# S4D token mixing, rotary attention and a ternary-weight feed-forward block

A Trainium2 kernel in raw Bass, and a series of changes to it. Each change is traced through the code, then its result is given.

`program` runs four phases in order, all but `ffn_weight_phase` working on one resident SBUF tensor `X` of 16 batches, and all sharing one PSUM tensor `ps` of 8 banks: `s4d_phase`, `attention_phase`, `ffn_weight_phase` and `ffn_phase`. Inside each phase every engine has its own instruction stream in an `nc.Block()`, and counted semaphores such as `a_stat`, `f_sc` or `f_v` are what order one engine against another. The attention phase normalises each batch with `bn_stats` and `bn_aggr` on the vector engine and takes the power -0.5 on the pool engine. The feed-forward phase walks 32 tiles, two per batch: it quantises by adding 1536 into fp16, transposes on the tensor engine, subtracts 1536 on the way out of PSUM, and multiplies by ternary weights in four chunks of 512 columns. Buffers with two slots, such as `gate` and `sq`, are reused under waits whose thresholds grow with the tile index `T`.

## The inputs

The reference program's inputs, by name, type and shape:

~~~text
x: float32 [16, 256, 64, 2]
L0_tok_log_dt: float32 [256]
L0_tok_log_w_real: float32 [256, 64]
L0_tok_w_imag: float32 [256, 64]
L0_attn_ln_w: float32 [512]
L0_attn_ln_b: float32 [512]
L0_attn_W_in: float32 [512, 1536]
L0_attn_W_out: float32 [512, 512]
L0_ffn_w1: float32 [2048, 512]
L0_ffn_g1: float32 [512]
L0_ffn_w2: float32 [2048, 512]
L0_ffn_g2: float32 [512]
L0_ffn_w3: float32 [512, 2048]
L0_ffn_g3: float32 [2048]
~~~

## The kernel

This version passes the check below. Parts that the changes do not touch are left out, as marked.

~~~python
from contextlib import ExitStack
import numpy as np
import concourse.bass as bass
from concourse import mybir
F32 = mybir.dt.float32
F16 = mybir.dt.float16
I32 = mybir.dt.int32
ALU = mybir.AluOpType
ACT = mybir.ActivationFunctionType
AX = mybir.AxisListType
P = 128
B, S, D = 16, 256, 512
N = 64
HEADS, DH = 16, 32
HID = 2048
KD = D // P
LB = 8
LA = D // LB
MAGIC = 1.5 * 2.0 ** 23
TWO_PI = 2.0 * np.pi
LN_EPS = 1e-5
def shape_constants():
# ... lines 23 to 67 left out
def s4d_phase(nc, ps, X, mats, io):
    HC = 8
    STEPS = S // HC
    POOL_T = 1
    with ExitStack() as ctx:
        def sb(name, shape, dt=F32):
            return ctx.enter_context(nc.sbuf_tensor(name, shape, dt))
        def sem(name):
            return ctx.enter_context(nc.semaphore(name))
# ... lines 77 to 83 left out
        O = X[:].rearrange("p c t l -> p (c t l)").rearrange("p (c b g) -> p c b g", c=B, b=LB)
# ... lines 85 to 88 left out
        with ExitStack() as pre:
            def tmp(name, shape, dt=F32):
                return pre.enter_context(nc.sbuf_tensor(name, shape, dt))
# ... lines 92 to 104 left out
            SMALL_ANGLE = 23
            TABLE0 = SMALL_ANGLE + 19
            TABLE_OPS = 4
            with nc.Block() as block:
                @block.sync
                def _(sp):
                    sp.dma_start(mats[:], io["c_mats"]).then_inc(s_load, 16)
                    for hb in range(2):
                        sp.dma_start(wraw[:, 0, hb, :], io["L0_tok_w_imag"][hb * P:(hb + 1) * P, :]).then_inc(s_load, 16)
                        sp.dma_start(wraw[:, 1, hb, :], io["L0_tok_log_w_real"][hb * P:(hb + 1) * P, :]).then_inc(s_load, 16)
                    sp.dma_start(lg[:, 0, :], io["L0_tok_log_dt"].rearrange("(o h) -> o h", o=1).broadcast_to([P, S])).then_inc(s_load, 16)
                    sp.dma_start(steps[:], io["c_steps"]).then_inc(s_load, 16)
                    sp.dma_start(cols[:], io["c_cols"]).then_inc(s_load, 16)
                    for q in range(4):
                        sp.dma_start(craw[:, 4 * q:4 * q + 4, :, :],
                                     io["x"][4 * q:4 * q + 4].rearrange("c (k p) n r -> p c k (n r)", p=P)).then_inc(s_lc, 16)
# ... lines 121 to 150 left out
                def _(act):
                    act.wait_ge(s_wT, 1)
                    act.copy(wi[:], ps[:, 0, 0:S]).then_inc(s_act, 1)
                    act.copy(lg[:, 1, :], ps[:, 1, 0:S]).then_inc(s_act, 1)
                    for j in range(8):
                        c4, hb = j // 2, j % 2
                        act.wait_ge(s_pe, j + 1)
                        act.copy(ca[:, hb * P:(hb + 1) * P, 4 * c4:4 * c4 + 4].rearrange("p h c -> p c h"),
                                 ps[:, 2 + j % 4, :].rearrange("p (c h) -> p c h", c=4)).then_inc(s_ev, 1)
                    for j in range(8):
                        act.wait_ge(s_pe, 9 + j)
                        act.copy(cb[:].rearrange("p h c -> p (h c)")[:, j * 512:(j + 1) * 512], ps[:, 2 + j % 4, :]).then_inc(s_ev, 1)
                    act.wait_ge(s_dve, SMALL_ANGLE)
                    act.activation(sm[3][:], sm[1][:], ACT.Sin).then_inc(s_act, 1)
                    act.activation(sm[4][:], sm[1][:], ACT.Sin, scale=0.5).then_inc(s_act, 1)
                    act.activation(sm[5][:], sm[2][:], ACT.Tanh, scale=0.5).then_inc(s_act, 1)
                    for s in range(3):
                        act.wait_ge(s_dve, TABLE0 + TABLE_OPS * s + 4)
                        act.activation(km[:], km[:], ACT.Sin, scale=-TWO_PI * (1 - 2.0 ** -22), bias=cols[:, 1:2]).then_inc(s_act, 1)
                        act.activation(dc[:], dc[:], ACT.Exp).then_inc(s_act, 1)
                        dsts = [[u2], [v1, v2], [ge1, ge2]][s]
                        first = [0, 1, 3][s]
                        for n, dst in enumerate(dsts):
                            for j in range(4):
                                act.wait_ge(s_pe, 17 + 4 * (first + n) + j)
                                act.copy(dst[:].rearrange("p h l -> p (h l)")[:, j * 512:(j + 1) * 512], ps[:, 2 + j, :]).then_inc(s_ev, 1)
                @block.vector
                def _(dve):
                    ch = Chain(dve, s_dve)
                    L = ch.link
# ... lines 181 to 251 left out
        with ExitStack() as mn:
            def tmp(name, shape, dt=F32):
                return mn.enter_context(nc.sbuf_tensor(name, shape, dt))
# ... lines 255 to 263 left out
                def _(dve):
                    def step(i, k, warm):
                        h = bass.ds(i * HC, HC)
                        n = i + 1
                        if warm:
                            dve.wait_ge(s_mm, i - 1)
                        dve.tensor_tensor(rr[:, k].rearrange("p h (a c) -> p h a c", a=8), u1[:, h, :].unsqueeze(3).to_broadcast([P, HC, 8, 8]),
                                          v1[:, h, :].unsqueeze(2).to_broadcast([P, HC, 8, 8]), ALU.mult).then_inc(s_ra, 1)
                        dve.tensor_tensor(t1[:, k], ca[:, h, :].unsqueeze(3).to_broadcast([P, HC, B, LB]),
                                          ge1[:, h, :].unsqueeze(2).to_broadcast([P, HC, B, LB]), ALU.mult).then_inc(s_t1, 1)
                        dve.wait_ge(s_ra, n)
                        dve.wait_ge(s_rb, n)
                        dve.tensor_tensor(rr[:, k], rr[:, k], ra[:, k], ALU.add).then_inc(s_rr, 1)
                    step(0, 0, False)
                    step(1, 1, False)
                    with dve.Fori(1, STEPS // 2) as j:
                        step(2 * j, 0, True)
                        step(2 * j + 1, 1, True)
                @block.gpsimd
                def _(pool):
                    def step(i, k, warm):
                        h = bass.ds(i * HC, HC)
                        if warm:
                            pool.wait_ge(s_rr, i - 1)
                        pool.tensor_tensor(ra[:, k].rearrange("p h (a c) -> p h a c", a=8), u2[:, h, :].unsqueeze(3).to_broadcast([P, HC, 8, 8]),
                                           v2[:, h, :].unsqueeze(2).to_broadcast([P, HC, 8, 8]), ALU.mult).then_inc(s_rb, 1)
                        if warm:
                            pool.wait_ge(s_mm, i - 1)
                        pool.tensor_tensor(t2[:, k], cb[:, h, :].unsqueeze(3).to_broadcast([P, HC, B, LB]),
                                           ge2[:, h, :].unsqueeze(2).to_broadcast([P, HC, B, LB]), ALU.mult).then_inc(s_t2, 1)
                    step(0, 0, False)
                    step(1, 1, False)
                    with pool.Fori(1, STEPS // 2) as j:
                        step(2 * j, 0, True)
                        step(2 * j + 1, 1, True)
# ... lines 299 to 327 left out
                def _(act):
                    def step(i, k):
                        act.wait_ge(s_mm, i + 1)
                        act.copy(O[:, :, :, bass.ds(i * (HC // 2), HC // 2)].rearrange("p c b g -> p g c b"),
                                 ps[:, k, :].rearrange("p (g c b) -> p g c b", g=HC // 2, c=B)).then_inc(s_out, 1)
                    with act.Fori(0, STEPS // 2) as j:
                        step(2 * j, 0)
                        step(2 * j + 1, 1)
                    act.wait_ge(s_out, STEPS)
                    for c in range(B):
                        act.wait_ge(s_tp, 2 * c + 2)
                        for q in range(2):
                            bank = 2 + (2 * c + q) % 6
                            act.copy(X[:, c, :, 256 * q:256 * q + 256].rearrange("p t (b a) -> p b t a", b=4),
                                     ps[:, bank, :].rearrange("p (b t a) -> p b t a", b=4, t=2)).then_inc(s_x, 1)
# ... lines 343 to 346 left out
def attention_weights(nc, ps, io, wi_hi, wi_lo, wo_hi, wo_lo, bias, unq, uno):
    with ExitStack() as ctx:
        def sb(name, shape, dt=F32):
            return ctx.enter_context(nc.sbuf_tensor(name, shape, dt))
        def sem(name):
            return ctx.enter_context(nc.semaphore(name))
# ... lines 353 to 369 left out
        with nc.Block() as block:
            @block.sync
            def _(sp):
                sp.dma_start(wi[:], io["L0_attn_W_in"].rearrange("(k p) f -> p k f", p=P)).then_inc(w_loaded, 16)
                sp.dma_start(wo[:], io["L0_attn_W_out"].rearrange("(k p) f -> p k f", p=P)).then_inc(w_loaded, 16)
                with nc.allow_non_contiguous_dma("512 scalars to partitions"):
                    sp.dma_start(lnw[:], io["L0_attn_ln_w"].rearrange("(k p) -> p k", p=P)).then_inc(w_loaded, 16)
                    sp.dma_start(lnb[:], io["L0_attn_ln_b"].rearrange("(k p) -> p k", p=P)).then_inc(w_loaded, 16)
            @block.tensor
            def _(pe):
                pe.wait_ge(w_bias_cols, KD)
                for n in range(3):
                    for k in range(KD):
                        ins = pe.matmul(ps[:, n, :], lnb_b[:, k, :], wi[:, k, n * D:(n + 1) * D], start=(k == 0), stop=(k == KD - 1))
                ins.then_inc(w_bias_done, 1)
            @block.gpsimd
            def _(pool):
                pool.wait_ge(w_max, 1)
                pool.partition_all_reduce(amx[:], mx[:], P, bass.bass_isa.ReduceOp.max).then_inc(w_all, 1)
            @block.scalar
            def _(act):
                act.wait_ge(w_scaled, 1)
                for k in range(KD):
                    act.wait_ge(w_scaled, 1 + 2 * k)
                    act.copy(wi_hi[:, k, :], wi[:, k, :]).then_inc(w_hi, 1)
                    act.wait_ge(w_scaled, 2 + 2 * k)
                    act.copy(wo_hi[:, k, :], wo[:, k, :]).then_inc(w_hi, 1)
            @block.vector
            def _(dve):
                ch = Chain(dve, w_chain)
                L = ch.link
# ... lines 401 to 433 left out
def attention_phase(nc, ps, X, mats, io):
    SCALE = 1.0 / float(np.sqrt(DH))
    ROT = DH // 2
    KM = 96
    with ExitStack() as ctx:
        def sb(name, shape, dt=F32):
            return ctx.enter_context(nc.sbuf_tensor(name, shape, dt))
        def sem(name):
            return ctx.enter_context(nc.semaphore(name))
        wi_hi, wi_lo = sb("wi_hi", [P, KD, 3 * D], F16), sb("wi_lo", [P, KD, 3 * D], F16)
        wo_hi, wo_lo = sb("wo_hi", [P, KD, D], F16), sb("wo_lo", [P, KD, D], F16)
        bias = sb("qkv_bias", [P, 3, D])
        unq, uno = sb("unq", [P, 1]), sb("uno", [P, 1])
        attention_weights(nc, ps, io, wi_hi, wi_lo, wo_hi, wo_lo, bias, unq[:], uno[:])
        rope = sb("rope", [P, 3, 2, ROT // 2])
        ident16 = sb("ident16", [P, P], F16)
        ones = sb("ones", [P, DH])
        half = sb("minus_half", [P, 2])
        xh = sb("xh", [P, 2, D])
        xT_hi, xT_lo = sb("xT_hi", [P, KD, S], F16), sb("xT_lo", [P, KD, S], F16)
        qk = sb("qk", [P, 2, 2, D])
        ro1, ro2 = sb("ro1", [P, 2, 2 * HEADS, ROT // 2, 2]), sb("ro2", [P, 2, 2 * HEADS, ROT // 2, 2])
        V = sb("V", [P, 2, D])
        qs = sb("qs", [P, 2, HEADS, 3, DH], F16)
        ks = sb("ks", [P, 2, HEADS, 3, DH], F16)
        QT, KT = sb("QT", [P, HEADS, S], F16), sb("KT", [P, HEADS, S], F16)
        mneg = sb("mneg", [P, 2, HEADS], F16)
        mrow = sb("mrow", [P, S], F16)
        PT = sb("PT", [P, 4, 2, 2, S])
# ... lines 463 to 468 left out
        PAIRS = [slice(0, 2), slice(2, 4)]
# ... lines 470 to 487 left out
        PER = 18
# ... lines 489 to 499 left out
        class First:
            def of(self, name, t):
                return RING0 + t, t, 0
        def bank16(bank):
            return ps[:, bank, :].bitcast(F16)
        def run(eng, it):
# ... lines 506 to 511 left out
        with nc.Block() as block:
            @block.sync
            def _(sp):
                sp.dma_start(rope[:], io["c_rope"]).then_inc(a_const, 16)
                sp.dma_start(ident16[:], io["c_ident16"]).then_inc(a_const, 16)
                sp.dma_start(KT[KM:KM + HEADS, :, :], io["c_onehot"]).then_inc(a_const, 16)
            @block.gpsimd
            def _(pool):
                pool.memset(ones[:], 1.0).then_inc(a_set, 1)
                pool.memset(half[:], -0.5).then_inc(a_set, 1)
                pool.wait_ge(a_set, 2)
                pool.wait_ge(a_stat, 5)
                pool.tensor_tensor(rs1[:], ve1[:], half[:], ALU.pow).then_inc(a_pow1, 1)
                def it(c, cur, nxt, nn, prev):
                    if nxt:
                        for t in range(2):
                            pool.wait_ge(a_hi, 4 * (c + 1) + 2 * t + 1)
                            pool.tensor_copy(qs[:, t, :, 2, :], qs[:, t, :, 0, :]).then_inc(a_dup, 1)
                            pool.wait_ge(a_hi, 4 * (c + 1) + 2 * t + 2)
                            pool.tensor_copy(ks[:, t, :, 1, :], ks[:, t, :, 0, :]).then_inc(a_dup, 1)
                    if nn:
                        pool.wait_ge(a_stat, 5 * (c + 3))
                        pool.tensor_tensor(rs1[:], ve1[:], half[:], ALU.pow).then_inc(a_pow1, 1)
                    if cur:
                        pool.wait_ge(a_stat2, 5 * (c + 1))
                        pool.tensor_tensor(rs2[:], ve2[:], half[:], ALU.pow).then_inc(a_pow2, 1)
                run(pool, it)
            @block.tensor
            def _(pe):
                pe.wait_ge(a_const, 3 * 16)
                pe.wait_ge(a_set, 2)
# ... lines 543 to 566 left out
                def it(c, cur, nxt, nn, prev):
# ... lines 568 to 623 left out
                    def stacks(t):
                        pe.wait_ge(a_lo, 4 * (c + 1) + 2 * t + 2)
                        pe.wait_ge(a_dup, 4 * (c + 1) + 2 * t + 2)
                        for i in range(4):
                            bank, s, m = r.of("T", 4 * t + i)
# ... lines 629 to 654 left out
            def _(act):
# ... lines 656 to 660 left out
                def it(c, cur, nxt, nn, prev):
                    r = Ring(c, cur, nxt, nn)
                    def high(t):
                        act.wait_ge(a_rope, 8 * (c + 1) + 4 * t + 4)
                        act.copy(qs[:, t, :, 0, :], qk[:, t, 0, :].rearrange("p (h d) -> p h d", h=HEADS)).then_inc(a_hi, 1)
                        act.copy(ks[:, t, :, 0, :], qk[:, t, 1, :].rearrange("p (h d) -> p h d", h=HEADS)).then_inc(a_hi, 1)
                    def exps(g):
                        for pr in range(2):
# ... lines 669 to 677 left out
                    def stacks_out(t):
                        for i in range(4):
# ... lines 680 to 682 left out
                            act.copy(dst[0:KM, 8 * (i % 2):8 * (i % 2) + 8, t * P:(t + 1) * P],
                                     bank16(bank)[0:KM, :].rearrange("p (h q) -> p h q", h=8)).then_inc(ring_free[s], 1)
                    if cur:
                        exps(0)
# ... lines 687 to 706 left out
                x_hi(First(), 0)
                run(act, it)
            @block.vector
            def _(dve):
                tt, ts, stt = dve.tensor_tensor, dve.tensor_scalar, dve.scalar_tensor_tensor
                def normalise(b):
                    n = 5 * b
                    if not isinstance(b, int) or b:
                        dve.wait_ge(a_xh, 2 * b)
                    for t in range(2):
                        dve.bn_stats(st1[:, t, :], X[:, b, t, :]).then_inc(a_stat, 1)
                    for t in range(2):
                        dve.wait_ge(a_stat, n + 1 + t)
                        dve.bn_aggr(mv1[:, t, :], st1[:, t, :]).then_inc(a_stat, 1)
                    dve.wait_ge(a_stat, n + 4)
                    ts(ve1[:], mv1[:, :, 1], LN_EPS, None, ALU.add).then_inc(a_stat, 1)
                def normalised(b):
                    dve.wait_ge(a_pow1, b + 1)
                    ts(rx1[:], rs1[:], 256.0, None, ALU.mult).then_inc(a_rx, 1)
                    dve.wait_ge(a_rx, b + 1)
                    for t in range(2):
                        ts(xh[:, t, :], X[:, b, t, :], mv1[:, t, 0:1], rx1[:, t:t + 1], ALU.subtract, ALU.mult).then_inc(a_xh, 1)
# ... lines 729 to 734 left out
                def it(c, cur, nxt, nn, prev):
# ... lines 736 to 746 left out
                    def rotate(t):
# ... lines 748 to 753 left out
                        def table(k):
                            return rope[:, k, t, :].unsqueeze(1).to_broadcast([P, 2 * HEADS, ROT // 2])
                        tt(o1, rot, table(0).unsqueeze(3).to_broadcast([P, 2 * HEADS, ROT // 2, 2]), ALU.mult).then_inc(a_rope, 1)
                        tt(o2[:, :, :, 0], rot[:, :, :, 1], table(1), ALU.mult).then_inc(a_rope, 1)
                        tt(o2[:, :, :, 1], rot[:, :, :, 0], table(2), ALU.mult).then_inc(a_rope, 1)
                        dve.wait_ge(a_rope, n + 3)
                        tt(rot, o1, o2, ALU.add).then_inc(a_rope, 1)
                    def low(t):
                        for q, (dst, part) in enumerate(((qs, 1), (ks, 2))):
                            dve.wait_ge(a_hi, 4 * (c + 1) + 2 * t + q + 1)
# ... lines 764 to 781 left out
                    if cur:
                        dve.wait_ge(a_mT, c + 1)
                        dve.tensor_copy(mrow[KM:KM + HEADS, :], bank16(CTX0 + 1)[KM:KM + HEADS, 0:S]).then_inc(a_m1, 1)
                        dve.wait_ge(a_m1, c + 1)
                        dve.tensor_copy(QT[KM:KM + HEADS, :, :], mrow[KM:KM + HEADS, :].unsqueeze(1).to_broadcast([HEADS, HEADS, S])).then_inc(a_mrow, 1)
                    if nxt:
                        rotate(0)
# ... lines 789 to 810 left out
                            bank, s, m = r.of("V", t)
                            dve.wait_ge(ring_full[s], m + 1)
                            stt(out=V[:, t, :], in0=ps[:, bank, :], scalar=2.0 ** -16, in1=bias[:, 2, :], op0=ALU.mult, op1=ALU.add).then_inc(ring_free[s], 1)
                    if nn:
                        x_lo(r, c + 2)
                    if cur:
                        n = 5 * c
                        for t in range(2):
                            bank, s, m = r.of("O", t)
                            dve.wait_ge(ring_full[s], m + 1)
                            stt(out=z[:, t, :], in0=ps[:, bank, :], scalar=uno[:, 0:1], in1=X[:, c, t, :], op0=ALU.mult, op1=ALU.add).then_inc(ring_free[s], 1)
                        for t in range(2):
                            bank, s, m = r.of("O", t)
                            dve.wait_ge(ring_free[s], m + 1)
                            dve.bn_stats(st2[:, t, :], z[:, t, :]).then_inc(a_stat2, 1)
                        for t in range(2):
                            dve.wait_ge(a_stat2, n + 1 + t)
                            dve.bn_aggr(mv2[:, t, :], st2[:, t, :]).then_inc(a_stat2, 1)
                        dve.wait_ge(a_stat2, n + 4)
                        ts(ve2[:], mv2[:, :, 1], LN_EPS / 4, None, ALU.add).then_inc(a_stat2, 1)
                def second_norm(b):
                    dve.wait_ge(a_pow2, b + 1)
                    for t in range(2):
                        ts(X[:, b, t, :], z[:, t, :], mv2[:, t, 0:1], rs2[:, t:t + 1], ALU.subtract, ALU.mult).then_inc(a_h, 1)
                    dve.wait_ge(a_h, 2 * b + 2)
# ... lines 836 to 840 left out
def ffn_weight_phase(nc, ps, mats, io, w1T, w2T, w3T, atanh):
    PIECE, PIECES = 1024, HID * D // P // 1024
    HALVINGS = 3
    with ExitStack() as ctx:
        def sb(name, shape, dt=F32):
            return ctx.enter_context(nc.sbuf_tensor(name, shape, dt))
        def sem(name):
            return ctx.enter_context(nc.semaphore(name))
# ... lines 849 to 859 left out
        g_tanh, g_tern, g_T, g_Tv, g_Ta, g_half, g_sqrt = (sem(n) for n in ("g_tanh", "g_tern", "g_T", "g_Tv", "g_Ta", "g_half", "g_sqrt"))
        def bank16(bank):
            return ps[:, bank, :].bitcast(F16)
        def out_of(w, i):
# ... lines 864 to 866 left out
        with nc.Block() as block:
            @block.sync
            def _(sp):
                sp.dma_start(ident16[:], io["c_ident16"]).then_inc(g_id, 16)
                for w, name in enumerate(("L0_ffn_w1", "L0_ffn_w2", "L0_ffn_w3")):
                    if w == 2:
                        sp.wait_ge(g_tern, PIECES)
                    sp.dma_start(raw[:, w % 2, :].rearrange("p (j d) -> p j d", j=16 if w < 2 else 4),
                                 io[name].rearrange("(j p) d -> p j d", p=P)).then_inc(g_load[w], 16)
            @block.gpsimd
            def _(pool):
                pool.memset(ones[:], 1.0).then_inc(g_ones, 1)
            @block.tensor
            def _(pe):
                pe.wait_ge(g_ones, 1)
                pe.wait_ge(g_id, 16)
                for w in range(3):
                    pe.wait_ge(g_sum, w + 1)
                    pe.matmul(ps[:, 0, w:w + 1], ones[:], rs[:, w:w + 1], start=True, stop=True).then_inc(g_tot, 1)
                    for i in range(8):
                        pe.wait_ge(g_tern, PIECES * w + (PIECES if w == 2 else PIECES // 2 * (i // KD + 1)))
                        n = 8 * w + i
                        if n >= 4:
                            pe.wait_ge((g_Tv, g_Ta)[n % 2], (n - 4) // 2 + 1)
                        for b in range(8):
                            if w < 2:
                                at = (8 * (i // KD) + b) * D + (i % KD) * P
                            else:
                                at = (b % 4) * HID + (2 * i + b // 4) * P
                            ins = pe.transpose(bank16(2 + n % 4)[:, b * P:(b + 1) * P], tern[:, at:at + P], ident16[:])
                        ins.then_inc(g_T, 1)
            @block.scalar
            def _(act):
                for w in range(3):
                    act.wait_ge(g_inv, w + 1)
                    for i in range(PIECES):
                        cols = slice(i * PIECE, (i + 1) * PIECE)
                        act.activation(raw[:, w % 2, cols], raw[:, w % 2, cols], ACT.Tanh, scale=inv[:, w:w + 1]).then_inc(g_tanh, 1)
                    for i in range(1, 8, 2):
                        act.wait_ge(g_T, 8 * w + i + 1)
                        act.copy(out_of(w, i), bank16(2 + i % 4)[:, :]).then_inc(g_Ta, 1)
                for r in range(HALVINGS):
                    act.wait_ge(g_half, r + 1)
                    act.activation(a[1][:], a[0][:], ACT.Sqrt).then_inc(g_sqrt, 1)
            @block.vector
            def _(dve):
                ch = Chain(dve, g_chain)
                L = ch.link
# ... lines 915 to 923 left out
                for w in range(3):
                    total(w)
                    for i in range(PIECES):
                        cols = slice(i * PIECE, (i + 1) * PIECE)
                        dve.wait_ge(g_tanh, PIECES * w + i + 1)
                        if w and i == 0:
                            dve.wait_ge(g_T, 8 * w)
                        ts(tern[:, cols], raw[:, w % 2, cols], MAGIC, -MAGIC, ALU.add, ALU.add).then_inc(g_tern, 1)
                    for i in range(0, 8, 2):
                        dve.wait_ge(g_T, 8 * w + i + 1)
                        dve.tensor_copy(out_of(w, i), bank16(2 + i % 4)[:, :]).then_inc(g_Tv, 1)
                s, = (mean[:],)
                for r in range(HALVINGS):
# ... lines 937 to 947 left out
                L(ts(a[4][:], a[3][:], 1.0 / 15, None, ALU.mult))
                for k in (13, 11, 9, 7, 5, 3):
                    L(stt(out=a[4][:], in0=a[4][:], scalar=1.0 / k, in1=a[3][:], op0=ALU.add, op1=ALU.mult))
                L(stt(out=atanh, in0=a[4][:], scalar=1.0, in1=s, op0=ALU.add, op1=ALU.mult))
                L(ts(atanh, atanh, 2.0 ** HALVINGS, None, ALU.mult))
def ffn_phase(nc, ps, X, io, w1T, w2T, w3T, atanh, out):
    OFFSET = 1536.0
    RMS_EPS = 1e-8
    CHUNKS = HID // 512
    with ExitStack() as ctx:
        def sb(name, shape, dt=F32):
            return ctx.enter_context(nc.sbuf_tensor(name, shape, dt))
        def sem(name):
            return ctx.enter_context(nc.semaphore(name))
        g12 = sb("g12", [P, 2, D])
        g3 = sb("g3", [P, HID])
        at127 = sb("at127", [P, 3])
        half = sb("f_halfb", [P, 1])
        off = sb("f_off", [P, 2])
        ident16 = sb("f_ident16", [P, P], F16)
        u = sb("f_u", [P, 2, D])
        q = sb("f_qq", [P, 2, D], F16)
        qT = sb("f_qT", [P, 2, KD, P], F16)
        sqx = sb("f_sqx", [P, D])
        sq = sb("f_sqo", [P, 2, 512])
        gate = sb("f_gate", [P, 2, 512])
        v = sb("f_vv", [P, HID])
        u3 = sb("f_u3b", [P, HID])
        q3 = sb("f_q3b", [P, HID], F16)
        q3T = sb("f_q3Tb", [P, HID // P, P], F16)
        z = sb("f_zb", [P, D])
        amax = sb("f_amaxb", [P, 2])
        ssum, msq, rms = sb("f_ssum", [P, 1]), sb("f_msq", [P, 1]), sb("f_rms", [P, 1])
        top, topr = sb("f_top", [P, 2]), sb("f_topr", [P, 2])
        s12 = sb("f_s12", [P, 2])
        d12 = sb("f_d12", [P, 2, 2])
        ss3, am3 = sb("f_ss3", [P, CHUNKS]), sb("f_am3b", [P, CHUNKS])
        t3 = [sb(f"f_t3{i}", [P, 1]) for i in range(8)]
        rms3 = sb("f_rms3", [P, 1])
        s3 = sb("f_s3b", [P, 1])
        d3 = sb("f_d3b", [P, 2])
        st, mv, ve, rz = sb("f_stb", [P, 6]), sb("f_mv", [P, 2]), sb("f_ve", [P, 1]), sb("f_rz", [P, 1])
        names = ("f_const f_set f_half f_u f_am f_ssq f_pow f_sc f_q f_qT f_qTo f_a f_b f_silu f_v f_sq f_u3 f_am3 f_s3 f_pow3 "
                 "f_q3 f_q3T f_q3oa f_q3ov f_y f_z f_st f_powz f_h f_out").split()
        K = {n: sem(n + "_s") for n in names}
        SC, S3, ST = 5, 10, 3
        def bank16(bank):
            return ps[:, bank, :].bitcast(F16)
        def run(eng, tile):
            tile(0, 0, False, True, True, False)
            tile(0, 1, True, True, True, False)
            with eng.Fori(1, B - 1) as c:
# ... lines 1000 to 1005 left out
        with nc.Block() as block:
            @block.sync
            def _(sp):
                sp.dma_start(ident16[:], io["c_ident16"]).then_inc(K["f_const"], 16)
                for i, name in enumerate(("L0_ffn_g1", "L0_ffn_g2")):
                    sp.dma_start(g12[:, i, :], io[name].rearrange("(o d) -> o d", o=1).broadcast_to([P, D])).then_inc(K["f_const"], 16)
                sp.dma_start(g3[:], io["L0_ffn_g3"].rearrange("(o d) -> o d", o=1).broadcast_to([P, HID])).then_inc(K["f_const"], 16)
                def store(c):
                    sp.wait_ge(K["f_h"], 2 * (c + 1))
                    sp.dma_start(out[c].rearrange("(p t) d -> p t d", t=2), X[:, c]).then_inc(K["f_out"], 16)
                with sp.Fori(0, B) as c:
                    store(c)
                sp.wait_ge(K["f_out"], 16 * B)
            @block.gpsimd
            def _(pool):
                pool.memset(half[:], -0.5).then_inc(K["f_half"], 1)
                pool.wait_ge(K["f_half"], 1)
                pool.wait_ge(K["f_const"], 4 * 16)
                def gains(c, t, T, first):
                    if not first:
                        pool.wait_ge(K["f_q"], 2 * T)
                    for i in range(2):
                        pool.tensor_tensor(u[:, i, :], X[:, c, t, :], g12[:, i, :], ALU.mult).then_inc(K["f_u"], 1)
                def power_front(T):
                    pool.wait_ge(K["f_sc"], SC * T + 1)
                    pool.tensor_tensor(rms[:], msq[:], half[:], ALU.pow).then_inc(K["f_pow"], 1)
                def tile(c, t, back, front, ahead, both):
                    T = 2 * c + t
                    for j in range(CHUNKS):
                        pool.wait_ge(K["f_v"], CHUNKS * T + j + 1)
                        cols = slice(512 * j, 512 * j + 512)
                        pool.tensor_tensor(u3[:, cols], v[:, cols], g3[:, cols], ALU.mult).then_inc(K["f_u3"], 1)
                    if front:
                        gains(c + 1, t, T + 2, False)
                    pool.wait_ge(K["f_s3"], S3 * T + 4)
                    pool.tensor_tensor(rms3[:], t3[2][:], half[:], ALU.pow).then_inc(K["f_pow3"], 1)
                    if front:
                        power_front(T + 2)
                    if back:
                        power_last(T - 1)
                def power_last(T):
                    pool.wait_ge(K["f_st"], ST * T + 3)
                    pool.tensor_tensor(rz[:], ve[:], half[:], ALU.pow).then_inc(K["f_powz"], 1)
                for T in range(2):
                    gains(0, T, T, T == 0)
                    power_front(T)
                run(pool, tile)
                power_last(2 * B - 1)
            @block.tensor
            def _(pe):
                pe.wait_ge(K["f_const"], 4 * 16)
                def inputs(T, first):
                    pe.wait_ge(K["f_q"], 2 * T + 2)
                    if not first:
                        pe.wait_ge(K["f_qTo"], T)
                    for i in range(2):
                        for k in range(KD):
                            ins = pe.transpose(bank16(7)[:, (KD * i + k) * P:(KD * i + k + 1) * P], q[:, i, k * P:(k + 1) * P], ident16[:])
                    ins.then_inc(K["f_qT"], 1)
                def last_product(T, c, t, fill):
                    pe.wait_ge(K["f_q3"], T + 1)
                    for b in range(2):
                        if not (isinstance(T, int) and T == 0):
                            pe.wait_ge(K[("f_q3oa", "f_q3ov")[b]], T)
                        for k in range(8):
                            kk = 8 * b + k
                            ins = pe.transpose(bank16(4 + b)[:, k * P:(k + 1) * P], q3[:, kk * P:(kk + 1) * P], ident16[:])
                        ins.then_inc(K["f_q3T"], 1)
                    fill()
                    if not (isinstance(T, int) and T == 0):
                        pe.wait_ge(K["f_z"], T)
                    for k in range(HID // P):
                        if k % 8 == 0:
                            pe.wait_ge(K[("f_q3oa", "f_q3ov")[k // 8]], T + 1)
                        ins = pe.matmul(ps[:, 6, :], q3T[:, k, :], w3T[:, k, :], start=(k == 0), stop=(k == HID // P - 1))
                    ins.then_inc(K["f_y"], 1)
                def tile(c, t, back, front, ahead, both):
                    T = 2 * c + t
                    pe.wait_ge(K["f_qTo"], T + 1)
                    for j in range(CHUNKS):
                        for i, (wT, full, free) in enumerate(((w1T, "f_a", "f_silu"), (w2T, "f_b", "f_v"))):
                            if not (isinstance(T, int) and T == 0 and j < 2):
                                pe.wait_ge(K[free], CHUNKS * T + j - 1)
                            for k in range(KD):
                                ins = pe.matmul(ps[:, 2 * i + j % 2, :], qT[:, i, k, :], wT[:, k, 512 * j:512 * j + 512],
                                                start=(k == 0), stop=(k == KD - 1))
                            ins.then_inc(K[full], 1)
                    def fill():
                        if ahead:
                            inputs(T + 1, False)
                    if back:
                        cb, tb = before(c, t)
                        last_product(T - 1, cb, tb, fill)
                    else:
                        fill()
                inputs(0, True)
                run(pe, tile)
                last_product(2 * B - 1, B - 1, 1, lambda: None)
            @block.scalar
            def _(act):
                act.wait_ge(K["f_set"], 3)
                def sum_squares(c, t, T):
                    if not (isinstance(T, int) and T == 0):
                        act.wait_ge(K["f_ssq"], T)
                    act.activation(sqx[:], X[:, c, t, :], ACT.Square, accum_out=ssum[:]).then_inc(K["f_ssq"], 1)
                def quantise(T):
                    act.wait_ge(K["f_sc"], SC * T + 4)
                    for i in range(2):
                        act.activation(q[:, i, :], u[:, i, :], ACT.Identity, scale=s12[:, i:i + 1], bias=off[:, 0:1]).then_inc(K["f_q"], 1)
                def inputs_out(T):
                    act.wait_ge(K["f_qT"], T + 1)
                    act.activation(qT[:].rearrange("p i k q -> p (i k q)"), bank16(7)[:, :], ACT.Identity, bias=off[:, 1:2]).then_inc(K["f_qTo"], 1)
                def q3_out(T):
                    act.wait_ge(K["f_q3T"], 2 * T + 2)
                    act.activation(q3T[:, 0:8, :].rearrange("p k q -> p (k q)"), bank16(4)[:, :], ACT.Identity, bias=off[:, 1:2]).then_inc(K["f_q3oa"], 1)
                def square(T, j):
                    act.wait_ge(K["f_v"], CHUNKS * T + j + 1)
                    if not (isinstance(T, int) and T == 0 and j < 2):
                        act.wait_ge(K["f_sq"], CHUNKS * T + j - 1)
                    act.activation(sq[:, j % 2, :], v[:, 512 * j:512 * j + 512], ACT.Square, accum_out=ss3[:, j:j + 1]).then_inc(K["f_sq"], 1)
                def tile(c, t, back, front, ahead, both):
                    T = 2 * c + t
                    def silu(j):
                        act.wait_ge(K["f_a"], CHUNKS * T + j + 1)
                        if not (isinstance(T, int) and T == 0 and j < 2):
                            act.wait_ge(K["f_v"], CHUNKS * T + j - 1)
                        act.activation(gate[:, j % 2, :], ps[:, j % 2, :], ACT.Silu, scale=d12[:, t, 0:1]).then_inc(K["f_silu"], 1)
                    silu(0)
# ... lines 1134 to 1142 left out
                    if front:
                        sum_squares(c + 1, t, T + 2)
                    act.wait_ge(K["f_s3"], S3 * T + 9)
                    act.activation(q3[:], u3[:], ACT.Identity, scale=s3[:], bias=off[:, 0:1]).then_inc(K["f_q3"], 1)
                    if ahead:
                        inputs_out(T + 1)
# ... lines 1149 to 1158 left out
            def _(dve):
                tt, ts, stt = dve.tensor_tensor, dve.tensor_scalar, dve.scalar_tensor_tensor
                ts(at127[:], atanh, 1.0 / 127, None, ALU.mult).then_inc(K["f_set"], 1)
                def front_a(c, t, T):
                    dve.wait_ge(K["f_u"], 2 * T + 2)
                    dve.tensor_reduce(amax[:], u[:], AX.X, ALU.max, apply_absolute_value=True).then_inc(K["f_am"], 1)
                    dve.wait_ge(K["f_ssq"], T + 1)
                    ts(msq[:], ssum[:], 1.0 / D, RMS_EPS, ALU.mult, ALU.add).then_inc(K["f_sc"], 1)
                def front_b(c, t, T):
                    n = SC * T
# ... lines 1169 to 1176 left out
                def largest(T, j):
                    dve.wait_ge(K["f_u3"], CHUNKS * T + j + 1)
                    dve.tensor_reduce(am3[:, j:j + 1], u3[:, 512 * j:512 * j + 512], AX.X, ALU.max, apply_absolute_value=True).then_inc(K["f_am3"], 1)
                def finish(c, t, T):
# ... lines 1181 to 1183 left out
                def residual(c, t, T):
                    n = ST * T
                    dve.wait_ge(K["f_y"], T + 1)
                    stt(out=z[:], in0=ps[:, 6, :], scalar=d3[:, t:t + 1], in1=X[:, c, t, :], op0=ALU.mult, op1=ALU.add).then_inc(K["f_z"], 1)
                    dve.wait_ge(K["f_z"], T + 1)
                    dve.bn_stats(st[:], z[:]).then_inc(K["f_st"], 1)
                    dve.wait_ge(K["f_st"], n + 1)
                    dve.bn_aggr(mv[:], st[:]).then_inc(K["f_st"], 1)
                    dve.wait_ge(K["f_st"], n + 2)
                    ts(ve[:], mv[:, 1:2], LN_EPS, None, ALU.add).then_inc(K["f_st"], 1)
                def q3_out(T):
                    dve.wait_ge(K["f_q3T"], 2 * T + 2)
                    ts(q3T[:, 8:16, :].rearrange("p k q -> p (k q)"), bank16(5)[:, :], -OFFSET, None, ALU.add).then_inc(K["f_q3ov"], 1)
                def tile(c, t, back, front, ahead, both):
                    T = 2 * c + t
                    cb, tb = before(c, t)
                    def value(j):
                        dve.wait_ge(K["f_silu"], CHUNKS * T + j + 1)
                        dve.wait_ge(K["f_b"], CHUNKS * T + j + 1)
                        tt(v[:, 512 * j:512 * j + 512], ps[:, 2 + j % 2, :], gate[:, j % 2, :], ALU.mult).then_inc(K["f_v"], 1)
                    if back:
# ... lines 1205 to 1220 left out
                    def step(k, ins, wait=True):
                        ins.then_inc(K["f_s3"], 1)
                        if wait:
                            dve.wait_ge(K["f_s3"], n + k)
                    dve.wait_ge(K["f_sq"], CHUNKS * T + 4)
                    step(1, dve.tensor_reduce(x[0], ss3[:], AX.X, ALU.add))
                    d2 = d12[:, t, 1:2]
                    step(2, ts(x[1], x[0], d2, 1.0 / HID, ALU.mult, ALU.mult))
                    dve.wait_ge(K["f_am3"], CHUNKS * T + 4)
                    step(3, dve.tensor_reduce(x[3], am3[:], AX.X, ALU.max))
                    step(4, ts(x[2], x[1], d2, RMS_EPS, ALU.mult, ALU.add))
# ... lines 1232 to 1238 left out
                    step(9, ts(s3[:], x[7], x[4], 127.0, ALU.mult, ALU.mult), False)
                    step(10, tt(d3[:, t:t + 1], x[6], at127[:, 2:3], ALU.mult))
                    if front:
                        front_b(c + 1, t, T + 2)
                    if back:
                        residual(cb, tb, T - 1)
                dve.memset(off[:, 0:1], OFFSET).then_inc(K["f_set"], 1)
                dve.memset(off[:, 1:2], -OFFSET).then_inc(K["f_set"], 1)
                dve.wait_ge(K["f_set"], 3)
                for T in range(2):
                    front_a(0, T, T)
                    front_b(0, T, T)
                run(dve, tile)
# ... lines 1252 to 1255 left out
def program(nc, io, out):
    with ExitStack() as ctx:
        X = ctx.enter_context(nc.sbuf_tensor("X", [P, B, 2, D], F32))
        mats = ctx.enter_context(nc.sbuf_tensor("mats", [P, 5, P], F32))
        ps = ctx.enter_context(nc.psum_tensor("ps", [P, 8, 512], F32))
        s4d_phase(nc, ps, X, mats, io)
        attention_phase(nc, ps, X, mats, io)
        w1T = ctx.enter_context(nc.sbuf_tensor("w1T", [P, KD, HID], F16))
        w2T = ctx.enter_context(nc.sbuf_tensor("w2T", [P, KD, HID], F16))
        w3T = ctx.enter_context(nc.sbuf_tensor("w3T", [P, HID // P, D], F16))
        atanh = ctx.enter_context(nc.sbuf_tensor("atanh", [P, 3], F32))
        ffn_weight_phase(nc, ps, mats, io, w1T, w2T, w3T, atanh[:])
        ffn_phase(nc, ps, X, io, w1T, w2T, w3T, atanh[:], out)
_INS = ["x", "L0_tok_log_dt", "L0_tok_log_w_real", "L0_tok_w_imag", "L0_attn_ln_w", "L0_attn_ln_b", "L0_attn_W_in",
        "L0_attn_W_out", "L0_ffn_w1", "L0_ffn_g1", "L0_ffn_w2", "L0_ffn_g2", "L0_ffn_w3", "L0_ffn_g3"]
def kernel(**inputs):
# ... lines 1272 to 1276 left out
    io = {name: nc.dram_tensor(name, a.shape, mybir.dt.from_np(a.dtype), kind="ExternalInput").ap() for name, a in arrays.items()}
    out = nc.dram_tensor("out", (B, S, D), F32, kind="ExternalOutput").ap()
# ... lines 1279 to 1282 left out
~~~

## The check

Each version is built for the chip and then run in the instruction-level simulator with its race detector on. The run must end, and the outputs must be finite and agree with the reference within bounds. A version can fail by a data race (a PSUM bank conflict among them), a semaphore race, a deadlock, NaN or inf, wrong values, a read of memory that it has not written, or a refusal by the build. The simulator fills memory that was never written with NaN and refuses most reads of bytes that still belong to an earlier tile.

## Change 1, to the kernel above

~~~diff
--- before.py
+++ after.py
@@ -1018,8 +1018,8 @@
                 sp.wait_ge(K["f_out"], 16 * B)
             @block.gpsimd
             def _(pool):
-                pool.memset(half[:], -0.5).then_inc(K["f_half"], 1)
-                pool.wait_ge(K["f_half"], 1)
+                pool.memset(half[:], -0.5).then_inc(K["f_set"], 1)
+                pool.wait_ge(K["f_set"], 1)
                 pool.wait_ge(K["f_const"], 4 * 16)
                 def gains(c, t, T, first):
                     if not first:
~~~

The change makes the pool's memset of `half` in `ffn_phase` increment `f_set` instead of `f_half`, and makes the pool wait for `f_set` at 1. Two things are to be checked: whether the pool's wait on `f_set` at 1 guarantees that `half` is written before `power_front` reads it, and whether the waits on `f_set` at 3 guarantee that `at127` and both columns of `off` are written.

`pool.memset(half[:], -0.5)` adds 1 to `f_set`, and the next line waits for `f_set` at 1. The vector engine adds to the same semaphore: its first instruction `ts(at127[:], atanh, 1.0 / 127, None, ALU.mult)` adds 1, and the memsets of `off[:, 0:1]` and `off[:, 1:2]` add 2 more. Four increments now come from two independent streams, with no wait between the pool's one and the vector engine's first.

A semaphore holds a count and not its source. If `at127` lands first, the pool's wait passes while its own memset is unfinished, so the wait does not prove `half` written before `power_front` reads it as the exponent. A wait that either engine can meet is a semaphore race.

The scalar and vector engines wait for `f_set` at 3, once the exact total. Now the pool's 1 plus `at127` and `off[:, 0:1]` make 3, with `off[:, 1:2]` still uncounted. This second fault sits at a count of 3; the pool's wait needs only 1, so it is met first.

Verdict: it fails with a semaphore race.

Result: the version failed with a semaphore race.

~~~text
SemaphoreRace: Pool (I-4025) waits for semaphore $173 f_set_s >= 1, which can be met by Pool (I-4023) (incremented it to 1) and also by DVE (I-5063) (incremented it to 2), DVE (I-5064) (incremented it to 3): on hardware the wait may pass after either.
~~~

## Change 2, to the kernel above

~~~diff
--- before.py
+++ after.py
@@ -968,8 +968,7 @@
         u = sb("f_u", [P, 2, D])
         q = sb("f_qq", [P, 2, D], F16)
         qT = sb("f_qT", [P, 2, KD, P], F16)
-        sqx = sb("f_sqx", [P, D])
-        sq = sb("f_sqo", [P, 2, 512])
+        sq = sb("f_sqo", [P, 512])
         gate = sb("f_gate", [P, 2, 512])
         v = sb("f_vv", [P, HID])
         u3 = sb("f_u3b", [P, HID])
@@ -1105,9 +1104,7 @@
             def _(act):
                 act.wait_ge(K["f_set"], 3)
                 def sum_squares(c, t, T):
-                    if not (isinstance(T, int) and T == 0):
-                        act.wait_ge(K["f_ssq"], T)
-                    act.activation(sqx[:], X[:, c, t, :], ACT.Square, accum_out=ssum[:]).then_inc(K["f_ssq"], 1)
+                    act.activation(sq[:], X[:, c, t, :], ACT.Square, accum_out=ssum[:]).then_inc(K["f_ssq"], 1)
                 def quantise(T):
                     act.wait_ge(K["f_sc"], SC * T + 4)
                     for i in range(2):
@@ -1120,9 +1117,7 @@
                     act.activation(q3T[:, 0:8, :].rearrange("p k q -> p (k q)"), bank16(4)[:, :], ACT.Identity, bias=off[:, 1:2]).then_inc(K["f_q3oa"], 1)
                 def square(T, j):
                     act.wait_ge(K["f_v"], CHUNKS * T + j + 1)
-                    if not (isinstance(T, int) and T == 0 and j < 2):
-                        act.wait_ge(K["f_sq"], CHUNKS * T + j - 1)
-                    act.activation(sq[:, j % 2, :], v[:, 512 * j:512 * j + 512], ACT.Square, accum_out=ss3[:, j:j + 1]).then_inc(K["f_sq"], 1)
+                    act.activation(sq[:], v[:, 512 * j:512 * j + 512], ACT.Square, accum_out=ss3[:, j:j + 1]).then_inc(K["f_sq"], 1)
                 def tile(c, t, back, front, ahead, both):
                     T = 2 * c + t
                     def silu(j):
~~~

The change replaces `sqx` and the two-slot `sq` with one `sq` of 512 columns and removes the waits on `f_ssq` and `f_sq` from `sum_squares` and `square`. Two things are to be checked: whether successive activations that write `sq` are ordered without those waits, and whether the vector engine has read `ssum` and `ss3` before the scalar engine writes them again.

`square(T, j)` now writes the one `sq[:]` for every `j`, and its only wait is `act.wait_ge(K["f_v"], CHUNKS * T + j + 1)`. At `T` = 0 that is `f_v` at 1 for `j` = 0 and at 2 for `j` = 1. The second `f_v` count comes from `value(1)`, which waits for `f_silu` at 2 and `f_b` at 2: two `silu` activations and the matmuls. The calls of `square` are in left-out lines; the `silu(0)` printed ahead of them points to `silu` running one chunk ahead, and a `silu(1)` issued before `square(0, 0)` says nothing of that write. The completion of `square(0, 0)` is counted on `f_sq`, which no wait in `square` names any more.

So `square(0, 1)` writes the 512 columns of `sq` with nothing proving the write of `square(0, 0)` complete, and two unordered writes of the same bytes are a data race. In the same tile `sum_squares(c + 1, t, T + 2)` also writes `sq`, behind no wait of its own. The printed uses of `sq` are outputs only, the sums leaving through `accum_out`, so a chip would lose no printed result; the check's rule is what breaks.

The vector engine's read of `ss3` adds the first `f_s3` count of a tile, and the scalar engine waits for `S3 * T + 9` before that tile's `q3`. Its read of `ssum` counts on `f_sc`. The removed waits named neither.

Verdict: it fails with a data race.

Result: the version failed with a data race.

~~~text
RaceCondition: Single-core race (core 0)
WRITE(f_sqo) without proper synchronization with prior op WRITE(f_sqo) which is Activation instruction #584, but this WRITE is only synchronized with Activation instructions through #583.
Prior Instruction I-4792 : ACT Activation wait:S[f_v_s]>=1 out=[dt.float32@f_sqo_set:[[512, 128], [1, 512]], dt.float32@f_ss3_set:[[4, 128], [1, 1]]] in=[dt.float32@f_vv_set:[[2048, 128], [1, 512]], 0, 1, 0] func=ActivationFunctionType.Square  update:S[f_sq_s]++1
Current Instruction I-4797 : ACT Activation wait:S[f_v_s]>=2 out=[dt.float32@f_sqo_set:[[512, 128], [1, 512]], dt.float32@f_ss3_set+1:[[4, 128], [1, 1]]] in=[dt.float32@f_vv_set+512:[[2048, 128], [1, 512]], 0, 1, 0] func=ActivationFunctionType.Square  update:S[f_sq_s]++1
~~~

## Change 3, to the kernel above

This one passes the check and is taken as given; later changes start from it.

~~~diff
--- before.py
+++ after.py
@@ -951,6 +951,7 @@
                 L(stt(out=atanh, in0=a[4][:], scalar=1.0, in1=s, op0=ALU.add, op1=ALU.mult))
                 L(ts(atanh, atanh, 2.0 ** HALVINGS, None, ALU.mult))
 def ffn_phase(nc, ps, X, io, w1T, w2T, w3T, atanh, out):
+    ROUND = MAGIC + 0x6600
     OFFSET = 1536.0
     RMS_EPS = 1e-8
     CHUNKS = HID // 512
@@ -962,7 +963,7 @@
         g12 = sb("g12", [P, 2, D])
         g3 = sb("g3", [P, HID])
         at127 = sb("at127", [P, 3])
-        half = sb("f_halfb", [P, 1])
+        half, held = sb("f_halfb", [P, 1]), sb("f_held", [P, 1])
         off = sb("f_off", [P, 2])
         ident16 = sb("f_ident16", [P, P], F16)
         u = sb("f_u", [P, 2, D])
~~~

## Change 4, on top of change 3

~~~diff
--- before.py
+++ after.py
@@ -448,6 +448,7 @@
         rope = sb("rope", [P, 3, 2, ROT // 2])
         ident16 = sb("ident16", [P, P], F16)
         ones = sb("ones", [P, DH])
+        held = sb("held", [P, 1])
         half = sb("minus_half", [P, 2])
         xh = sb("xh", [P, 2, D])
         xT_hi, xT_lo = sb("xT_hi", [P, KD, S], F16), sb("xT_lo", [P, KD, S], F16)
@@ -710,15 +711,16 @@
             def _(dve):
                 tt, ts, stt = dve.tensor_tensor, dve.tensor_scalar, dve.scalar_tensor_tensor
                 def normalise(b):
-                    n = 5 * b
+                    n = 6 * b
                     if not isinstance(b, int) or b:
                         dve.wait_ge(a_xh, 2 * b)
                     for t in range(2):
                         dve.bn_stats(st1[:, t, :], X[:, b, t, :]).then_inc(a_stat, 1)
+                    dve.wait_ge(a_stat, n + 2)
+                    dve.memset(held[:], 0.0).then_inc(a_stat, 1)
                     for t in range(2):
-                        dve.wait_ge(a_stat, n + 1 + t)
                         dve.bn_aggr(mv1[:, t, :], st1[:, t, :]).then_inc(a_stat, 1)
-                    dve.wait_ge(a_stat, n + 4)
+                    dve.wait_ge(a_stat, n + 5)
                     ts(ve1[:], mv1[:, :, 1], LN_EPS, None, ALU.add).then_inc(a_stat, 1)
                 def normalised(b):
                     dve.wait_ge(a_pow1, b + 1)
@@ -814,7 +816,7 @@
                     if nn:
                         x_lo(r, c + 2)
                     if cur:
-                        n = 5 * c
+                        n = 6 * c
                         for t in range(2):
                             bank, s, m = r.of("O", t)
                             dve.wait_ge(ring_full[s], m + 1)
@@ -823,10 +825,11 @@
                             bank, s, m = r.of("O", t)
                             dve.wait_ge(ring_free[s], m + 1)
                             dve.bn_stats(st2[:, t, :], z[:, t, :]).then_inc(a_stat2, 1)
+                        dve.wait_ge(a_stat2, n + 2)
+                        dve.memset(held[:], 0.0).then_inc(a_stat2, 1)
                         for t in range(2):
-                            dve.wait_ge(a_stat2, n + 1 + t)
                             dve.bn_aggr(mv2[:, t, :], st2[:, t, :]).then_inc(a_stat2, 1)
-                        dve.wait_ge(a_stat2, n + 4)
+                        dve.wait_ge(a_stat2, n + 5)
                         ts(ve2[:], mv2[:, :, 1], LN_EPS / 4, None, ALU.add).then_inc(a_stat2, 1)
                 def second_norm(b):
                     dve.wait_ge(a_pow2, b + 1)
@@ -967,14 +970,15 @@
         off = sb("f_off", [P, 2])
         ident16 = sb("f_ident16", [P, P], F16)
         u = sb("f_u", [P, 2, D])
-        q = sb("f_qq", [P, 2, D], F16)
+        q = sb("f_qq", [P, 2, D])
         qT = sb("f_qT", [P, 2, KD, P], F16)
         sqx = sb("f_sqx", [P, D])
         sq = sb("f_sqo", [P, 2, 512])
         gate = sb("f_gate", [P, 2, 512])
         v = sb("f_vv", [P, HID])
         u3 = sb("f_u3b", [P, HID])
-        q3 = sb("f_q3b", [P, HID], F16)
+        q3 = sb("f_q3b", [P, HID])
+        low, low3 = q[:].bitcast(F16).rearrange("p i (d w) -> p i d w", w=2)[:, :, :, 0], q3[:].bitcast(F16).rearrange("p (d w) -> p d w", w=2)[:, :, 0]
         q3T = sb("f_q3Tb", [P, HID // P, P], F16)
         z = sb("f_zb", [P, D])
         amax = sb("f_amaxb", [P, 2])
@@ -1061,7 +1065,7 @@
                         pe.wait_ge(K["f_qTo"], T)
                     for i in range(2):
                         for k in range(KD):
-                            ins = pe.transpose(bank16(7)[:, (KD * i + k) * P:(KD * i + k + 1) * P], q[:, i, k * P:(k + 1) * P], ident16[:])
+                            ins = pe.transpose(bank16(7)[:, (KD * i + k) * P:(KD * i + k + 1) * P], low[:, i, k * P:(k + 1) * P], ident16[:])
                     ins.then_inc(K["f_qT"], 1)
                 def last_product(T, c, t, fill):
                     pe.wait_ge(K["f_q3"], T + 1)
@@ -1070,7 +1074,7 @@
                             pe.wait_ge(K[("f_q3oa", "f_q3ov")[b]], T)
                         for k in range(8):
                             kk = 8 * b + k
-                            ins = pe.transpose(bank16(4 + b)[:, k * P:(k + 1) * P], q3[:, kk * P:(kk + 1) * P], ident16[:])
+                            ins = pe.transpose(bank16(4 + b)[:, k * P:(k + 1) * P], low3[:, kk * P:(kk + 1) * P], ident16[:])
                         ins.then_inc(K["f_q3T"], 1)
                     fill()
                     if not (isinstance(T, int) and T == 0):
~~~

The change puts a memset of `held` between `bn_stats` and `bn_aggr` in both attention normalisations, makes `q` and `q3` 32-bit, and transposes their low halves through `low` and `low3`. Two things are to be checked: whether the pool's waits on `a_stat` and `a_stat2` cover the writes of `ve1` and `ve2`, and whether those low halves hold the fp16 values that `inputs_out` and `q3_out` expect.

`normalise(0)` now adds six times to `a_stat`: two `bn_stats` reach 2, the memset of `held` 3, two `bn_aggr` 5, and `ts(ve1[:], mv1[:, :, 1], LN_EPS, None, ALU.add)` 6. That `ts` itself starts behind `dve.wait_ge(a_stat, n + 5)`. The pool still has `pool.wait_ge(a_stat, 5)` in front of `pool.tensor_tensor(rs1[:], ve1[:], half[:], ALU.pow)`.

The fifth increment, from the second `bn_aggr`, therefore releases the writer and the reader of `ve1` together. Nothing orders the pool's read after the write, so this is a data race, and `rs1` can be computed from bytes never written. The same gap recurs later: `5 * (c + 3)` is 15 at `c` = 0 against 18 for batch 2, and `5 * (c + 1)` is 5 against 6 for `ve2`.

The low halves are a second fault. `off[:, 0:1]` still holds 1536.0, whose fp32 pattern is 0x44C00000; for a zero input the low half is 0x0000, so `inputs_out` gives -1536 where 0 belongs. `q3_out` subtracts the same 1536. `attention_phase` comes before `ffn_phase`, so the race is met first.

Verdict: it fails with a data race.

Result: the version failed with a data race.

~~~text
RaceCondition: Single-core race (core 0)
READ(ve1) without proper synchronization with prior op WRITE(ve1) which is DVE instruction #207, but this READ is only synchronized with DVE instructions through #206.
Prior Instruction I-2883 : DVE TensorScalarPtr wait:S[a_stat]>=5 out=[dt.float32@ve1_set:[[2, 128], [1, 2]]] in=[dt.float32@mv1_set+1:[[4, 128], [2, 2]], 0.00001] op0=AluOpType.add reverse0=False op1=AluOpType.bypass reverse1=False apply_transpose=False is_tensor_scalar_addr=False is_scalar_tensor_tensor=False is_tensor_tensor_scan=False negate_second_output=False  update:S[a_stat]++1
Current Instruction I-1054 :  PL TensorTensor wait:S[a_stat]>=5 out=[dt.float32@rs1_set:[[2, 128], [1, 2]]] in=[dt.float32@ve1_set:[[2, 128], [1, 2]], dt.float32@minus_half_set:[[2, 128], [1, 2]]] op=AluOpType.pow  update:S[a_pow1]++1
~~~
